# A change to a kernel

A Trainium2 kernel in Tile for eight cores. Each change is traced through the code before it is run; then its result is given, and at the end why.

## The inputs

From the reference program:

~~~python
kernel_name = 'mk_seq_postln_d1_jaxref_r8_513749'
_drawn_inputs = setup_float32
def setup_float32(seed: int=0):
    np.random.seed(seed)
    _w = jnp.asarray
    def _L0_attn_setup():
        import jax, jax.numpy as jnp
        import numpy as np
        import math
        FEATURE_DIM = 128
        NUM_HEADS = 16
        HEAD_SIZE = FEATURE_DIM // NUM_HEADS
        key = jax.random.key(0)
        ks = jax.random.split(key, 5)
        B, T, C = (4, 256, FEATURE_DIM)
        scale = 1.0 / math.sqrt(C)
        x = jax.random.normal(ks[0], (B, T, C), dtype=jnp.float32)
        W_qkv = jax.random.uniform(ks[1], (3 * C, C), jnp.float32, -scale, scale)
        b_qkv = jax.random.uniform(ks[2], (3 * C,), jnp.float32, -scale, scale)
        W_out = jax.random.uniform(ks[3], (C, C), jnp.float32, -scale, scale)
        b_out = jax.random.uniform(ks[4], (C,), jnp.float32, -scale, scale)
        return {'x': x, 'W_qkv': W_qkv, 'b_qkv': b_qkv, 'W_out': W_out, 'b_out': b_out}
    _L0_attn_in = _L0_attn_setup()
    def _L0_ffn_setup():
        import jax, jax.numpy as jnp
        import numpy as np
        NUM_EXPERTS = 8
        TOP_K = 2
        ROUTE_SCALE = 1.0
        DIM = 128
        HID = 128
        B, S = (2, 512)
        key = jax.random.key(0)
        ks = jax.random.split(key, 9)
        sc = 0.05
        return {'x': jax.random.normal(ks[0], (B, S, DIM), dtype=jnp.float32), 'gate_w': jax.random.normal(ks[1], (NUM_EXPERTS, DIM), dtype=jnp.float32) * sc, 'w1': jax.random.normal(ks[2], (NUM_EXPERTS, HID, DIM), dtype=jnp.float32) * sc, 'w2': jax.random.normal(ks[3], (NUM_EXPERTS, DIM, HID), dtype=jnp.float32) * sc, 'w3': jax.random.normal(ks[4], (NUM_EXPERTS, HID, DIM), dtype=jnp.float32) * sc, 'sw1': jax.random.normal(ks[5], (HID, DIM), dtype=jnp.float32) * sc, 'sw2': jax.random.normal(ks[6], (DIM, HID), dtype=jnp.float32) * sc, 'sw3': jax.random.normal(ks[7], (HID, DIM), dtype=jnp.float32) * sc, 'expert_bias': jnp.zeros((NUM_EXPERTS,), dtype=jnp.float32)}
    _L0_ffn_in = _L0_ffn_setup()
    _d = {'L0_attn_x': _L0_attn_in['x'], 'L0_attn_W_qkv': _L0_attn_in['W_qkv'], 'L0_attn_b_qkv': _L0_attn_in['b_qkv'], 'L0_attn_W_out': _L0_attn_in['W_out'], 'L0_attn_b_out': _L0_attn_in['b_out'], 'L0_ffn_gate_w': _L0_ffn_in['gate_w'], 'L0_ffn_w1': _L0_ffn_in['w1'], 'L0_ffn_w2': _L0_ffn_in['w2'], 'L0_ffn_w3': _L0_ffn_in['w3'], 'L0_ffn_sw1': _L0_ffn_in['sw1'], 'L0_ffn_sw2': _L0_ffn_in['sw2'], 'L0_ffn_sw3': _L0_ffn_in['sw3'], 'L0_ffn_expert_bias': _L0_ffn_in['expert_bias']}
    _x0 = _d['L0_attn_x']
    _d['L0_attn_x'] = jax.random.normal(jax.random.fold_in(jax.random.key(0), 1), (32, 256, 128), dtype=_x0.dtype)
    del _x0
    return _d
def setup_float32(seed=0):
    import zlib
    import numpy as np
    out = dict(_drawn_inputs(seed))
    spreads = {'L0_ffn_expert_bias': (0.0, 0.31)}
    factors = {'L0_ffn_gate_w': 2.791}
    for name, (base, spread) in spreads.items():
        noise = np.random.default_rng([zlib.crc32(name.encode()), seed]).standard_normal(out[name].shape)
        drawn = base * np.exp(spread * noise) if base else spread * noise
        out[name] = jnp.asarray(drawn.astype(out[name].dtype))
    for name, factor in factors.items():
        out[name] = (out[name] * factor).astype(out[name].dtype)
    return out
def setup_inputs():
    return {k: jnp.asarray(v).astype(jnp.bfloat16) for k, v in setup_float32(0).items()}
~~~

## The kernel

This version passes the check below.

~~~python
import contextlib
import ml_dtypes
import numpy as np
import concourse.bass as bass
from concourse import mybir
BF = mybir.dt.bfloat16
F32 = mybir.dt.float32
I32 = mybir.dt.int32
U32 = mybir.dt.uint32
ACTF = mybir.ActivationFunctionType
ALU = mybir.AluOpType
NB = 4
T = 256
NH = 16
EPS = 1e-5
GROUPS = [list(range(8))]
SCALE = float(8 ** -0.5)
def input_shard_spec():
    ax = ("core_a", "core_b", "hbm")
    return {
        "L0_attn_x": (ax, None, None),
        "L0_ffn_w1": (ax, None, None),
        "L0_ffn_w2": (ax, None, None),
        "L0_ffn_w3": (ax, None, None),
    }
def kernel(tc, ins, outs):
    nc = tc.nc
    out = outs[0]
    bf = ml_dtypes.bfloat16
    cen_d = nc.inline_tensor((np.eye(128) - 1.0 / 128).astype(bf), name="cen")
    hm = np.zeros((128, 4), np.float32)
    for p in range(128):
        hm[p, (p // 8) % 4] = 1.0
    iot = np.tile(np.arange(8, dtype=np.float32)[None, :], (128, 1))
    cst_d = nc.inline_tensor(np.concatenate([hm, iot], axis=1), name="cst")
    ident_d = nc.inline_tensor(np.eye(128).astype(bf), name="ident")
    es = contextlib.ExitStack()
    const = es.enter_context(tc.sbuf_pool(name="const", bufs=1))
    work = es.enter_context(tc.sbuf_pool(name="work", bufs=2))
    hpool = es.enter_context(tc.sbuf_pool(name="hp", bufs=3))
    ppool = es.enter_context(tc.sbuf_pool(name="pp", bufs=12))
    ps_s = es.enter_context(tc.psum_pool(name="ps_s", bufs=2))
    ps_av = es.enter_context(tc.psum_pool(name="ps_av", bufs=1))
    ps_m = es.enter_context(tc.psum_pool(name="ps_m", bufs=3))
    xv = ins["L0_attn_x"][:, :, :].rearrange("b (p t) c -> p b t c", t=2)
    xn = const.tile([128, NB, 2, 128], BF, name="xn")
    wqkv_n = const.tile([128, 3, 128], BF, name="wqkv_n")
    ident = const.tile([128, 128], BF, name="ident_sb")
    cst = const.tile([128, 12], F32, name="cst_sb")
    bcol = const.tile([128, 3], BF, name="bcol")
    nc.sync.dma_start(out=xn[:, 0], in_=xv[:, 0])
    nc.scalar.dma_start(out=wqkv_n[:], in_=ins["L0_attn_W_qkv"][:, :].rearrange("(a p) c -> p a c", p=128))
    nc.gpsimd.dma_start(out=ident[:], in_=ident_d[:, :])
    nc.gpsimd.dma_start(out=cst[:], in_=cst_d[:, :])
    bv = ins["L0_attn_b_qkv"][:].rearrange("(h t d) -> h d t", t=3, d=8)
    for i in range(3):
        nc.gpsimd.dma_start(out=bcol[:, i:i + 1], in_=bv[:, :, i].unsqueeze(2))
    nc.sync.dma_start(out=xn[:, 1:4], in_=xv[:, 1:4])
    wn = const.tile([128, 3, 2, 128], BF, name="wn")
    for i, n in enumerate(("w1", "w3", "w2")):
        nc.sync.dma_start(out=wn[:, i, 0, :], in_=ins["L0_ffn_" + n][0, :, :])
        nc.sync.dma_start(out=wn[:, i, 1, :], in_=ins["L0_ffn_s" + n][:, :])
    wo_n = const.tile([128, 128], BF, name="wo_n")
    nc.sync.dma_start(out=wo_n[:], in_=ins["L0_attn_W_out"][:, :])
    cen = const.tile([128, 128], BF, name="cen_sb")
    nc.sync.dma_start(out=cen[:], in_=cen_d[:, :])
    gw_n = const.tile([8, 128], BF, name="gw_n")
    nc.sync.dma_start(out=gw_n[:], in_=ins["L0_ffn_gate_w"][:, :])
    bocol = const.tile([128, 1], BF, name="bocol")
    nc.gpsimd.dma_start(out=bocol[:], in_=ins["L0_attn_b_out"][:].unsqueeze(1))
    ebias = const.tile([128, 8], BF, name="ebias")
    nc.gpsimd.dma_start(out=ebias[:], in_=ins["L0_ffn_expert_bias"][:].unsqueeze(0).to_broadcast([128, 8]))
    hmask, iota = cst[:, 0:4], cst[:, 4:12]
    nc.scalar.preload_act_table(ACTF.Exp)
    ones = const.tile([1, 128], BF, name="ones")
    nc.vector.memset(ones[:], 1.0)
    wT = const.tile([128, 3, 16, 8], BF, name="wT")
    xT = const.tile([128, NB, T], BF, name="xT")
    qT = const.tile([128, NB, T], BF, name="qT")
    kT = const.tile([128, NB, T], BF, name="kT")
    kM = const.tile([128, NB, 4, T], BF, name="kM")
    va = const.tile([128, NB, 2, NH, 9], BF, name="va")
    nc.gpsimd.memset(va[:], 1.0)
    wTf = wT[:].rearrange("p t h d -> p t (h d)")
    def transposes(dst_ps, srcs):
        for i, s in enumerate(srcs):
            nc.tensor.transpose(dst_ps[:, i, :], s, ident[:])
    def x_tr(b):
        pt = ps_m.tile([128, 2, 128], BF, name="pxt", tag="m")
        transposes(pt, [xn[:, b, 0, :], xn[:, b, 1, :]])
        nc.vector.tensor_copy(xT[:, b, :], pt[:].rearrange("p a b -> p (a b)"))
    def qk(b, head=False):
        pq = ps_m.tile([128, 2, T], F32, name="pq", tag="m")
        for i in (1, 0):
            nc.tensor.matmul(pq[:, i, :], wTf[:, i, :], xT[:, b, :], start=True, stop=True)
        if head:
            nc.scalar.activation(qT[:, b, :], pq[:, 0, :], ACTF.Identity, bias=bcolf[:, 0:1], scale=1.0)
        nc.vector.tensor_scalar(out=kT[:, b, :], in0=pq[:, 1, :], scalar1=bcolf[:, 1:2], scalar2=None, op0=ALU.add)
        if not head:
            nc.vector.tensor_scalar(out=qT[:, b, :], in0=pq[:, 0, :], scalar1=bcolf[:, 0:1], scalar2=None, op0=ALU.add)
        for j in range(4):
            eng = nc.vector if head else nc.gpsimd
            eng.tensor_scalar(out=kM[:, b, j, :], in0=kT[:, b, :], scalar1=hmask[:, j:j + 1], scalar2=None, op0=ALU.mult)
    def vproj(b):
        pv = ps_m.tile([128, 2, 128], F32, name="pv", tag="m")
        for t in range(2):
            nc.tensor.matmul(pv[:, t, :], xT[:, b, t * 128:(t + 1) * 128], wTf[:, 2, :], start=True, stop=True)
        nc.vector.tensor_copy(va[:, b, :, :, 0:8], pv[:].rearrange("p t (h d) -> p t h d", d=8))
    bcolf = const.tile([128, 3], F32, name="bcolf")
    x_tr(0)
    pw = ps_m.tile([128, 3, 128], BF, name="pw0", tag="m")
    transposes(pw, [wqkv_n[:, i, :] for i in range(3)])
    nc.scalar.copy(wT[:], pw[:].rearrange("p a c -> p (a c)").rearrange("p (h t d) -> p t h d", t=3, d=8))
    nc.vector.tensor_copy(bcolf[:], bcol[:])
    qk(0, head=True)
    wTo = const.tile([128, 3, 2, 128], BF, name="wTo")
    wTa = const.tile([128, 8, 3, 128], BF, name="wTa")
    woT = const.tile([128, 128], BF, name="woT")
    gT = const.tile([128, 8], BF, name="gT")
    brow = const.tile([1, 128], BF, name="brow")
    def weights1():
        for i in range(2):
            pw = ps_m.tile([128, 2, 128], BF, name="pw", tag="m")
            transposes(pw, [wn[:, i, 0, :], wn[:, i, 1, :]])
            nc.vector.tensor_copy(wTo[:, i], pw[:])
        pw = ps_m.tile([128, 3, 128], F32, name="pwc", tag="m")
        for k in range(2):
            nc.tensor.matmul(pw[:, k, :], wn[:, 2, k, :], cen[:], start=True, stop=True)
        nc.tensor.matmul(pw[:, 2, :], wo_n[:], cen[:], start=True, stop=True)
        nc.vector.tensor_copy(wTo[:, 2], pw[:, 0:2, :])
        nc.vector.tensor_copy(woT[:], pw[:, 2, :])
    def weights_gather():
        with tc.collective(replica_groups=GROUPS, shared_outs=[wTa[:]], sems=1) as cc:
            (recv,) = cc.sems
            inc = cc.remote_dma_broadcast_einops(wTa[:], wTc[:], remote_sem=recv, repeat="R p i c -> S p R i c")
            cc.wait_inc(recv, inc, acquire=[wTa[:]])
    wTc = const.tile([128, 3, 128], BF, name="wTc")
    def weights2():
        nc.gpsimd.tensor_copy(wTc[:], wTo[:, :, 0, :])
        pg = ps_m.tile([128, 8], BF, name="pgw", tag="m")
        nc.tensor.transpose(pg[:], gw_n[:], ident[0:8, 0:8])
        nc.vector.tensor_copy(gT[:], pg[:])
        pb = ps_m.tile([1, 128], F32, name="pbr", tag="m")
        nc.tensor.matmul(pb[:], bcol[:, 2:3], woT[:], start=True, stop=False)
        nc.tensor.matmul(pb[:], bocol[:], cen[:], start=False, stop=True)
        nc.vector.tensor_copy(brow[:], pb[:])
    def w_of(i, e):
        return wTa[:, e, i, :] if e < 8 else wTo[:, i, 1, :]
    pavs = {}
    def score_exp(b, s):
        j, i0 = s // 2, 2 * (s % 2)
        sc = ps_s.tile([128, 2, 2, T], F32, name="sc", tag="sc")
        for kt in range(2):
            for ii in range(2):
                i = i0 + ii
                nc.tensor.matmul(sc[:, ii, kt, :], kM[32 * i:32 * i + 32, b, j, kt * 128:(kt + 1) * 128],
                                 qT[32 * i:32 * i + 32, b, :], start=True, stop=True, tile_position=(32 * i, 0))
        pe = ppool.tile([128, 2, 2, T], BF, name="pe")
        nc.scalar.activation(pe[:], sc[:], ACTF.Exp, scale=SCALE)
        return pe
    def av_mm(b, s, pe):
        j, i0 = s // 2, 2 * (s % 2)
        if s == 0:
            pavs[b] = ps_av.tile([128, 2, NH, 9], F32, name="pav", tag="av")
        pav = pavs[b]
        for ii in range(2):
            h = 4 * (i0 + ii) + j
            for qt in range(2):
                for kt in range(2):
                    nc.tensor.matmul(pav[:, qt, h, :], pe[:, ii, kt, qt * 128:(qt + 1) * 128], va[:, b, kt, h, :],
                                     start=(kt == 0), stop=(kt == 1))
    x1 = const.tile([128, 8, 128], BF, name="x1")
    x1T = const.tile([128, NB, T], BF, name="x1T")
    sB = const.tile([128, 8, NB * T], BF, name="sB")
    ys = {}
    def rstd(var, n, eng):
        v = work.tile([128, n], F32, name=f"rv{n}")
        eng.tensor_scalar(out=v[:], in0=var, scalar1=EPS, scalar2=None, op0=ALU.add)
        y = work.tile([128, n], F32, name=f"ry{n}")
        eng.tensor_scalar(out=y[:].bitcast(I32), in0=v[:].bitcast(I32), scalar1=-0.5, scalar2=float(0x5F3759DF),
                          op0=ALU.mult, op1=ALU.add)
        t = work.tile([128, n], F32, name=f"rt{n}")
        for _ in range(3):
            eng.tensor_tensor(out=t[:], in0=y[:], in1=y[:], op=ALU.mult)
            eng.tensor_tensor(out=t[:], in0=t[:], in1=v[:], op=ALU.mult)
            eng.tensor_scalar(out=t[:], in0=t[:], scalar1=-0.5, scalar2=1.5, op0=ALU.mult, op1=ALU.add)
            eng.tensor_tensor(out=y[:], in0=y[:], in1=t[:], op=ALU.mult)
        return y
    def ln_stats(y_ps, n):
        st = work.tile([128, n, 6], F32, name=f"st{n}")
        mv = work.tile([128, n, 2], F32, name=f"mv{n}")
        for t in range(n):
            nc.vector.bn_stats(out=st[:, t, :], in_=y_ps[:, t, :])
            nc.vector.bn_aggr(out=mv[:, t, :], in_=st[:, t, :])
        return mv
    def ln_apply(y_ps, dst, rs, n):
        nc.vector.tensor_tensor(out=dst, in0=y_ps, in1=rs[:].unsqueeze(2).to_broadcast([128, n, 128]), op=ALU.mult)
    def post1(b):
        pav = pavs[b]
        rden = work.tile([128, 2, NH, 1], F32, name="rden")
        nc.vector.reciprocal(rden[:], pav[:, :, :, 8:9])
        av = work.tile([128, 2, NH, 8], BF, name="av")
        nc.vector.tensor_tensor(out=av[:], in0=pav[:, :, :, 0:8], in1=rden[:].to_broadcast([128, 2, NH, 8]), op=ALU.mult)
        pt = ps_m.tile([128, 2, 128], BF, name="pat", tag="m")
        transposes(pt, [av[:, t].rearrange("p h d -> p (h d)") for t in range(2)])
        avT = work.tile([128, 2, 128], BF, name="avT")
        nc.vector.tensor_copy(avT[:], pt[:])
        ys[b] = avT
    def post2(b, eng):
        avT = ys[b]
        py = ps_m.tile([128, 2, 128], F32, name="py", tag="m")
        for t in range(2):
            nc.tensor.matmul(py[:, t, :], xT[:, b, t * 128:(t + 1) * 128], cen[:], start=True, stop=False)
            nc.tensor.matmul(py[:, t, :], ones[:, 0:128], brow[:], start=False, stop=False)
            nc.tensor.matmul(py[:, t, :], avT[:, t, :], woT[:], start=False, stop=True)
        mv = ln_stats(py, 2)
        rs = rstd(mv[:, :, 1], 2, eng)
        ln_apply(py[:], x1[:, 2 * b:2 * b + 2, :], rs, 2)
    def post3(b):
        pt = ps_m.tile([128, 2, 128], BF, name="px1", tag="m")
        transposes(pt, [x1[:, 2 * b + t, :] for t in range(2)])
        nc.vector.tensor_copy(x1T[:, b, :], pt[:].rearrange("p a b -> p (a b)"))
    def routing(b0, nb):
        n = 2 * nb
        pg = ps_m.tile([128, n, 8], F32, name="pg", tag="m")
        for k in range(n):
            nc.tensor.matmul(pg[:, k, :], x1T[:, b0 + k // 2, (k % 2) * 128:(k % 2) * 128 + 128], gT[:], start=True, stop=True)
        sg = work.tile([128, n, 8], F32, name=f"sg{n}")
        nc.scalar.activation(sg[:], pg[:], ACTF.Tanh, scale=0.5)
        nc.vector.tensor_scalar(out=sg[:], in0=sg[:], scalar1=0.5, scalar2=0.5, op0=ALU.mult, op1=ALU.add)
        vb = work.tile([128, n, 8], F32, name=f"vb{n}")
        nc.vector.tensor_tensor(out=vb[:], in0=sg[:], in1=ebias[:].unsqueeze(1).to_broadcast([128, n, 8]), op=ALU.add)
        mx = work.tile([128, n, 8], F32, name=f"mx{n}")
        ix = work.tile([128, n, 8], U32, name=f"ix{n}")
        for t in range(n):
            nc.vector.max(mx[:, t, :], vb[:, t, :])
        for t in range(n):
            nc.vector.max_index(ix[:, t, :], mx[:, t, :], vb[:, t, :])
        mk = work.tile([128, 2, n, 8], F32, name=f"mk{n}")
        for c in range(2):
            nc.vector.tensor_tensor(out=mk[:, c], in0=iota.unsqueeze(1).to_broadcast([128, n, 8]),
                                    in1=ix[:, :, c:c + 1].to_broadcast([128, n, 8]), op=ALU.is_equal)
        nc.vector.tensor_tensor(out=mk[:, 0], in0=mk[:, 0], in1=mk[:, 1], op=ALU.add)
        ss = work.tile([128, n, 8], BF, name=f"ss{n}")
        nc.vector.tensor_tensor(out=ss[:], in0=mk[:, 0], in1=sg[:], op=ALU.mult)
        pst = ps_m.tile([8, n, 128], BF, name="pst", tag="m")
        for t in range(n):
            nc.tensor.transpose(pst[:, t, :], ss[:, t, :], ident[:])
        sT = work.tile([8, n, 128], BF, name=f"sT{n}")
        nc.vector.tensor_copy(sT[:], pst[:])
        for e in range(8):
            nc.sync.dma_start(out=sB[:, e, b0 * T:(b0 + nb) * T],
                              in_=sT[e:e + 1].rearrange("o a b -> o (a b)").unsqueeze(1).to_broadcast([1, 128, nb * T]))
    xs1 = const.tile([128, 8, NB * T], BF, name="xs1")
    xs2 = const.tile([128, 8, NB * T], BF, name="xs2")
    x1Tf = x1T[:].rearrange("p b t -> p (b t)")
    def scale_x(e, c0, n, eng2):
        sl = slice(c0, c0 + n)
        nc.vector.tensor_tensor(out=xs1[:, e, sl], in0=x1Tf[:, sl], in1=sB[:, e, sl], op=ALU.mult)
        eng2.tensor_tensor(out=xs2[:, e, sl], in0=xs1[:, e, sl], in1=sB[:, e, sl], op=ALU.mult)
    def xa(e, sl):
        return xs1[:, e, sl] if e < 8 else x1Tf[:, sl]
    def xb(e, sl):
        return xs2[:, e, sl] if e < 8 else x1Tf[:, sl]
    bs = const.tile([128, 9, 768], BF, name="bs")
    def b_pre(e, c0, n):
        pb = ps_m.tile([128, n], F32, name="pb", tag="m")
        nc.tensor.matmul(pb[:], w_of(1, e), xb(e, slice(c0, c0 + n)), start=True, stop=True)
        nc.vector.tensor_copy(bs[:, e, c0:c0 + n], pb[:])
    ot0 = const.tile([128, 6, 128], BF, name="ot0")
    ot1 = const.tile([128, 2, 128], BF, name="ot1")
    ev0 = const.tile([128, 8, 6, 128], BF, name="ev0")
    ev1 = const.tile([128, 8, 2, 128], BF, name="ev1")
    EORD = [8, 0, 1, 2, 3, 4, 5, 6, 7]
    fill = {k: [] for k in range(40)}
    def add(k, f, *a):
        fill[k].append((f, a))
    add(0, vproj, 0)
    for b in range(1, 4):
        add(2 * b - 2, x_tr, b)
        add(2 * b - 1, qk, b)
        add(2 * b, vproj, b)
    add(7, weights1)
    add(8, weights2)
    add(9, weights_gather)
    for b in range(3):
        add(8 * b + 9, post1, b)
        add(8 * b + 10, post2, b, nc.gpsimd)
        add(8 * b + 13, post3, b)
    add(22, routing, 0, 2)
    for e in range(8):
        add(25 + e // 2, scale_x, e, 0, 512, nc.gpsimd)
    for k, e in enumerate(EORD):
        add(26 + k // 2, b_pre, e, 0, 512)
    add(30, routing, 2, 1)
    pend = None
    for s in range(32):
        pe = score_exp(s // 8, s % 8)
        if pend is not None:
            av_mm(*pend)
        pend = (s // 8, s % 8, pe)
        for f, a in fill[s]:
            f(*a)
    av_mm(*pend)
    post1(3)
    for e in range(8):
        scale_x(e, 512, 256, nc.gpsimd)
    for e in EORD:
        b_pre(e, 512, 256)
    y0 = [ps_m.tile([128, 3, 128], F32, name="y0", tag="m") for _ in range(2)]
    for k, e in enumerate(EORD):
        pa = ps_s.tile([128, 768], F32, name="pa", tag="sc")
        nc.tensor.matmul(pa[:, 0:512], w_of(0, e), xa(e, slice(0, 512)), start=True, stop=True)
        nc.tensor.matmul(pa[:, 512:768], w_of(0, e), xa(e, slice(512, 768)), start=True, stop=True)
        sa = hpool.tile([128, 768], BF, name="sa")
        nc.scalar.activation(sa[:], pa[:], ACTF.Silu)
        hh = hpool.tile([128, 768], BF, name="hh")
        nc.vector.tensor_tensor(out=hh[:], in0=sa[:], in1=bs[:, e, :], op=ALU.mult)
        for t in range(6):
            nc.tensor.matmul(y0[t // 3][:, t % 3, :], hh[:, t * 128:(t + 1) * 128], w_of(2, e),
                             start=(k == 0 and t % 3 == 0), stop=False, skip_group_check=True)
        if k == 0:
            post2(3, nc.vector)
        if k == 2:
            post3(3)
            routing(3, 1)
    for t in range(6):
        nc.tensor.matmul(y0[t // 3][:, t % 3, :], x1Tf[:, t * 128:(t + 1) * 128], cen[:], start=False,
                         stop=(t % 3 == 2), skip_group_check=True)
    for g in range(2):
        mv = ln_stats(y0[g], 3)
        rs = rstd(mv[:, :, 1], 3, nc.gpsimd)
        ln_apply(y0[g][:], ot0[:, 3 * g:3 * g + 3, :], rs, 3)
    with tc.collective(replica_groups=GROUPS, shared_outs=[ev0[:]], sems=1) as cc:
        (recv,) = cc.sems
        inc = cc.remote_dma_broadcast_einops(ev0[:], ot0[:], remote_sem=recv, repeat="R p t c -> S p R t c")
        cc.wait_inc(recv, inc, acquire=[ev0[:]])
    ov = out[:, :, :].rearrange("(r b) (p t) c -> p r b (t c)", r=8, t=2)
    for b in range(3):
        nc.sync.dma_start(out=ov[:, :, b, :], in_=ev0[:, :, 2 * b:2 * b + 2, :].rearrange("p r t c -> p r (t c)"))
    y1 = ps_av.tile([128, 2, 128], F32, name="y1", tag="av")
    sl = slice(768, 1024)
    for k, e in enumerate(EORD):
        if e < 8:
            scale_x(e, 768, 256, nc.vector)
        pa = ps_s.tile([128, 2, 512], F32, name="pa1", tag="sc")
        nc.tensor.matmul(pa[:, 0, 0:256], w_of(0, e), xa(e, sl), start=True, stop=True)
        nc.tensor.matmul(pa[:, 1, 0:256], w_of(1, e), xb(e, sl), start=True, stop=True)
        sa = hpool.tile([128, 256], BF, name="sa1")
        nc.scalar.activation(sa[:], pa[:, 0, 0:256], ACTF.Silu)
        hh = hpool.tile([128, 256], BF, name="hh1")
        nc.vector.tensor_tensor(out=hh[:], in0=pa[:, 1, 0:256], in1=sa[:], op=ALU.mult)
        for t in range(2):
            nc.tensor.matmul(y1[:, t, :], hh[:, t * 128:(t + 1) * 128], w_of(2, e),
                             start=(k == 0 and t == 0), stop=False, skip_group_check=True)
    for t in range(2):
        nc.tensor.matmul(y1[:, t, :], x1Tf[:, 768 + t * 128:768 + (t + 1) * 128], cen[:], start=False,
                         stop=(t == 1), skip_group_check=True)
    mv = ln_stats(y1, 2)
    rs = rstd(mv[:, :, 1], 2, nc.vector)
    ln_apply(y1[:], ot1[:], rs, 2)
    with tc.collective(replica_groups=GROUPS, shared_outs=[ev1[:]], sems=1) as cc:
        (recv,) = cc.sems
        inc = cc.remote_dma_broadcast_einops(ev1[:], ot1[:], remote_sem=recv, repeat="R p t c -> S p R t c")
        cc.wait_inc(recv, inc, acquire=[ev1[:]])
    nc.sync.dma_start(out=ov[:, :, 3, :], in_=ev1[:].rearrange("p r t c -> p r (t c)"))
    es.close()
~~~

## The check

Each version is built for the chip and then run in the instruction-level simulator with its race detector on. The run must end, and the outputs must be finite and agree with the reference within bounds. A version can fail by a data race, a semaphore race, a deadlock, NaN or inf, wrong values, a read of memory that it has not written, or a refusal by the build. The simulator fills memory that was never written with NaN and refuses most reads of bytes that still belong to an earlier tile. Tile gives a tile its slot at its first write; tiles of one tag take their slots in the order in which the code first writes them, while other ready work may be reordered; a deadlock over slots is found when the kernel is built.

## Change 1, to the kernel above

~~~diff
--- before.py
+++ after.py
@@ -33,28 +33,27 @@
         hm[p, (p // 8) % 4] = 1.0
     iot = np.tile(np.arange(8, dtype=np.float32)[None, :], (128, 1))
     cst_d = nc.inline_tensor(np.concatenate([hm, iot], axis=1), name="cst")
-    ident_d = nc.inline_tensor(np.eye(128).astype(bf), name="ident")
     es = contextlib.ExitStack()
     const = es.enter_context(tc.sbuf_pool(name="const", bufs=1))
     work = es.enter_context(tc.sbuf_pool(name="work", bufs=2))
-    hpool = es.enter_context(tc.sbuf_pool(name="hp", bufs=3))
+    hpool = es.enter_context(tc.sbuf_pool(name="hp", bufs=4))
     ppool = es.enter_context(tc.sbuf_pool(name="pp", bufs=12))
-    ps_s = es.enter_context(tc.psum_pool(name="ps_s", bufs=2))
+    ps_s = es.enter_context(tc.psum_pool(name="ps_s", bufs=3))
     ps_av = es.enter_context(tc.psum_pool(name="ps_av", bufs=1))
-    ps_m = es.enter_context(tc.psum_pool(name="ps_m", bufs=3))
+    ps_m = es.enter_context(tc.psum_pool(name="ps_m", bufs=1))
+    ET = mybir.EngineType
+    es.enter_context(tc.manual_schedule(engines={ET.PE, ET.Activation}))
     xv = ins["L0_attn_x"][:, :, :].rearrange("b (p t) c -> p b t c", t=2)
     xn = const.tile([128, NB, 2, 128], BF, name="xn")
     wqkv_n = const.tile([128, 3, 128], BF, name="wqkv_n")
     ident = const.tile([128, 128], BF, name="ident_sb")
     cst = const.tile([128, 12], F32, name="cst_sb")
-    bcol = const.tile([128, 3], BF, name="bcol")
+    bcol = const.tile([128, 2], BF, name="bcol")
+    nc.scalar.dma_start(out=wqkv_n[:], in_=ins["L0_attn_W_qkv"][:, :].rearrange("(a p) c -> p a c", p=128))
     nc.sync.dma_start(out=xn[:, 0], in_=xv[:, 0])
-    nc.scalar.dma_start(out=wqkv_n[:], in_=ins["L0_attn_W_qkv"][:, :].rearrange("(a p) c -> p a c", p=128))
-    nc.gpsimd.dma_start(out=ident[:], in_=ident_d[:, :])
-    nc.gpsimd.dma_start(out=cst[:], in_=cst_d[:, :])
     bv = ins["L0_attn_b_qkv"][:].rearrange("(h t d) -> h d t", t=3, d=8)
-    for i in range(3):
-        nc.gpsimd.dma_start(out=bcol[:, i:i + 1], in_=bv[:, :, i].unsqueeze(2))
+    nc.sync.dma_start(out=bcol[:, 0:1], in_=bv[:, :, 0].unsqueeze(2))
+    nc.sync.dma_start(out=cst[:], in_=cst_d[:, :])
     nc.sync.dma_start(out=xn[:, 1:4], in_=xv[:, 1:4])
     wn = const.tile([128, 3, 2, 128], BF, name="wn")
     for i, n in enumerate(("w1", "w3", "w2")):
@@ -66,6 +65,11 @@
     nc.sync.dma_start(out=cen[:], in_=cen_d[:, :])
     gw_n = const.tile([8, 128], BF, name="gw_n")
     nc.sync.dma_start(out=gw_n[:], in_=ins["L0_ffn_gate_w"][:, :])
+    onesq = const.tile([128, 128], BF, name="onesq")
+    nc.gpsimd.memset(onesq[:], 1.0)
+    nc.gpsimd.affine_select(out=ident[:], in_=onesq[:], pattern=[[1, 128]], compare_op=ALU.is_equal, fill=0.0,
+                            base=0, channel_multiplier=-1)
+    nc.gpsimd.dma_start(out=bcol[:, 1:2], in_=bv[:, :, 2].unsqueeze(2))
     bocol = const.tile([128, 1], BF, name="bocol")
     nc.gpsimd.dma_start(out=bocol[:], in_=ins["L0_attn_b_out"][:].unsqueeze(1))
     ebias = const.tile([128, 8], BF, name="ebias")
@@ -89,40 +93,44 @@
         pt = ps_m.tile([128, 2, 128], BF, name="pxt", tag="m")
         transposes(pt, [xn[:, b, 0, :], xn[:, b, 1, :]])
         nc.vector.tensor_copy(xT[:, b, :], pt[:].rearrange("p a b -> p (a b)"))
-    def qk(b, head=False):
+    def masks(b, src, js):
+        for j in js:
+            nc.vector.tensor_scalar(out=kM[:, b, j, :], in0=src, scalar1=hmask[:, j:j + 1], scalar2=None, op0=ALU.mult)
+    def qk(b):
         pq = ps_m.tile([128, 2, T], F32, name="pq", tag="m")
         for i in (1, 0):
             nc.tensor.matmul(pq[:, i, :], wTf[:, i, :], xT[:, b, :], start=True, stop=True)
-        if head:
-            nc.scalar.activation(qT[:, b, :], pq[:, 0, :], ACTF.Identity, bias=bcolf[:, 0:1], scale=1.0)
-        nc.vector.tensor_scalar(out=kT[:, b, :], in0=pq[:, 1, :], scalar1=bcolf[:, 1:2], scalar2=None, op0=ALU.add)
-        if not head:
-            nc.vector.tensor_scalar(out=qT[:, b, :], in0=pq[:, 0, :], scalar1=bcolf[:, 0:1], scalar2=None, op0=ALU.add)
-        for j in range(4):
-            eng = nc.vector if head else nc.gpsimd
-            eng.tensor_scalar(out=kM[:, b, j, :], in0=kT[:, b, :], scalar1=hmask[:, j:j + 1], scalar2=None, op0=ALU.mult)
+        nc.vector.tensor_copy(kT[:, b, :], pq[:, 1, :])
+        nc.vector.tensor_scalar(out=qT[:, b, :], in0=pq[:, 0, :], scalar1=bqf[:, 0:1], scalar2=None, op0=ALU.add)
+        masks(b, kT[:, b, :], range(4))
     def vproj(b):
         pv = ps_m.tile([128, 2, 128], F32, name="pv", tag="m")
         for t in range(2):
             nc.tensor.matmul(pv[:, t, :], xT[:, b, t * 128:(t + 1) * 128], wTf[:, 2, :], start=True, stop=True)
         nc.vector.tensor_copy(va[:, b, :, :, 0:8], pv[:].rearrange("p t (h d) -> p t h d", d=8))
-    bcolf = const.tile([128, 3], F32, name="bcolf")
+    bqf = const.tile([128, 1], F32, name="bqf")
+    nc.vector.tensor_copy(bqf[:], bcol[:, 0:1])
     x_tr(0)
-    pw = ps_m.tile([128, 3, 128], BF, name="pw0", tag="m")
-    transposes(pw, [wqkv_n[:, i, :] for i in range(3)])
-    nc.scalar.copy(wT[:], pw[:].rearrange("p a c -> p (a c)").rearrange("p (h t d) -> p t h d", t=3, d=8))
-    nc.vector.tensor_copy(bcolf[:], bcol[:])
-    qk(0, head=True)
+    pw0 = ps_s.tile([128, 3, 128], BF, name="pw0", tag="sc")
+    transposes(pw0, [wqkv_n[:, i, :] for i in range(3)])
+    nc.scalar.copy(wT[:], pw0[:].rearrange("p a c -> p (a c)").rearrange("p (h t d) -> p t h d", t=3, d=8))
+    pqh = ps_s.tile([128, 2, 512], F32, name="pqh", tag="sc")
+    for i in (1, 0):
+        nc.tensor.matmul(pqh[:, i, 0:T], wTf[:, i, :], xT[:, 0, :], start=True, stop=True)
+    nc.vector.tensor_copy(kT[:, 0, :], pqh[:, 1, 0:T])
+    nc.scalar.activation(qT[:, 0, :], pqh[:, 0, 0:T], ACTF.Identity, bias=bqf[:, 0:1], scale=1.0)
+    masks(0, kT[:, 0, :], range(4))
     wTo = const.tile([128, 3, 2, 128], BF, name="wTo")
+    wTc = const.tile([128, 3, 128], BF, name="wTc")
     wTa = const.tile([128, 8, 3, 128], BF, name="wTa")
     woT = const.tile([128, 128], BF, name="woT")
     gT = const.tile([128, 8], BF, name="gT")
     brow = const.tile([1, 128], BF, name="brow")
-    def weights1():
-        for i in range(2):
-            pw = ps_m.tile([128, 2, 128], BF, name="pw", tag="m")
-            transposes(pw, [wn[:, i, 0, :], wn[:, i, 1, :]])
-            nc.vector.tensor_copy(wTo[:, i], pw[:])
+    def weights_tr(i):
+        pw = ps_m.tile([128, 2, 128], BF, name="pw", tag="m")
+        transposes(pw, [wn[:, i, 0, :], wn[:, i, 1, :]])
+        nc.vector.tensor_copy(wTo[:, i], pw[:])
+    def weights_mm():
         pw = ps_m.tile([128, 3, 128], F32, name="pwc", tag="m")
         for k in range(2):
             nc.tensor.matmul(pw[:, k, :], wn[:, 2, k, :], cen[:], start=True, stop=True)
@@ -130,41 +138,39 @@
         nc.vector.tensor_copy(wTo[:, 2], pw[:, 0:2, :])
         nc.vector.tensor_copy(woT[:], pw[:, 2, :])
     def weights_gather():
+        nc.gpsimd.tensor_copy(wTc[:], wTo[:, :, 0, :])
         with tc.collective(replica_groups=GROUPS, shared_outs=[wTa[:]], sems=1) as cc:
             (recv,) = cc.sems
             inc = cc.remote_dma_broadcast_einops(wTa[:], wTc[:], remote_sem=recv, repeat="R p i c -> S p R i c")
             cc.wait_inc(recv, inc, acquire=[wTa[:]])
-    wTc = const.tile([128, 3, 128], BF, name="wTc")
-    def weights2():
-        nc.gpsimd.tensor_copy(wTc[:], wTo[:, :, 0, :])
+    def weights_g():
         pg = ps_m.tile([128, 8], BF, name="pgw", tag="m")
         nc.tensor.transpose(pg[:], gw_n[:], ident[0:8, 0:8])
         nc.vector.tensor_copy(gT[:], pg[:])
         pb = ps_m.tile([1, 128], F32, name="pbr", tag="m")
-        nc.tensor.matmul(pb[:], bcol[:, 2:3], woT[:], start=True, stop=False)
+        nc.tensor.matmul(pb[:], bcol[:, 1:2], woT[:], start=True, stop=False)
         nc.tensor.matmul(pb[:], bocol[:], cen[:], start=False, stop=True)
         nc.vector.tensor_copy(brow[:], pb[:])
     def w_of(i, e):
         return wTa[:, e, i, :] if e < 8 else wTo[:, i, 1, :]
     pavs = {}
-    def score_exp(b, s):
-        j, i0 = s // 2, 2 * (s % 2)
-        sc = ps_s.tile([128, 2, 2, T], F32, name="sc", tag="sc")
+    def scores(b, j):
+        tl = [ps_s.tile([128, 2, 2, T], F32, name="sc", tag="sc") for _ in range(2)]
         for kt in range(2):
-            for ii in range(2):
-                i = i0 + ii
-                nc.tensor.matmul(sc[:, ii, kt, :], kM[32 * i:32 * i + 32, b, j, kt * 128:(kt + 1) * 128],
+            for i in range(4):
+                nc.tensor.matmul(tl[i // 2][:, i % 2, kt, :], kM[32 * i:32 * i + 32, b, j, kt * 128:(kt + 1) * 128],
                                  qT[32 * i:32 * i + 32, b, :], start=True, stop=True, tile_position=(32 * i, 0))
+        return tl
+    def expo(sc):
         pe = ppool.tile([128, 2, 2, T], BF, name="pe")
         nc.scalar.activation(pe[:], sc[:], ACTF.Exp, scale=SCALE)
         return pe
-    def av_mm(b, s, pe):
-        j, i0 = s // 2, 2 * (s % 2)
-        if s == 0:
+    def av_mm(b, j, half, pe):
+        if j == 0 and half == 0:
             pavs[b] = ps_av.tile([128, 2, NH, 9], F32, name="pav", tag="av")
         pav = pavs[b]
         for ii in range(2):
-            h = 4 * (i0 + ii) + j
+            h = 4 * (2 * half + ii) + j
             for qt in range(2):
                 for kt in range(2):
                     nc.tensor.matmul(pav[:, qt, h, :], pe[:, ii, kt, qt * 128:(qt + 1) * 128], va[:, b, kt, h, :],
@@ -172,7 +178,7 @@
     x1 = const.tile([128, 8, 128], BF, name="x1")
     x1T = const.tile([128, NB, T], BF, name="x1T")
     sB = const.tile([128, 8, NB * T], BF, name="sB")
-    ys = {}
+    avTs, yss, rss = {}, {}, {}
     def rstd(var, n, eng):
         v = work.tile([128, n], F32, name=f"rv{n}")
         eng.tensor_scalar(out=v[:], in0=var, scalar1=EPS, scalar2=None, op0=ALU.add)
@@ -180,47 +186,64 @@
         eng.tensor_scalar(out=y[:].bitcast(I32), in0=v[:].bitcast(I32), scalar1=-0.5, scalar2=float(0x5F3759DF),
                           op0=ALU.mult, op1=ALU.add)
         t = work.tile([128, n], F32, name=f"rt{n}")
-        for _ in range(3):
+        for _ in range(2):
             eng.tensor_tensor(out=t[:], in0=y[:], in1=y[:], op=ALU.mult)
-            eng.tensor_tensor(out=t[:], in0=t[:], in1=v[:], op=ALU.mult)
-            eng.tensor_scalar(out=t[:], in0=t[:], scalar1=-0.5, scalar2=1.5, op0=ALU.mult, op1=ALU.add)
-            eng.tensor_tensor(out=y[:], in0=y[:], in1=t[:], op=ALU.mult)
+            if eng is nc.vector:
+                eng.scalar_tensor_tensor(out=t[:], in0=t[:], scalar=-0.5, in1=v[:], op0=ALU.mult, op1=ALU.mult)
+                eng.scalar_tensor_tensor(out=y[:], in0=t[:], scalar=1.5, in1=y[:], op0=ALU.add, op1=ALU.mult)
+            else:
+                eng.tensor_tensor(out=t[:], in0=t[:], in1=v[:], op=ALU.mult)
+                eng.tensor_scalar(out=t[:], in0=t[:], scalar1=-0.5, scalar2=1.5, op0=ALU.mult, op1=ALU.add)
+                eng.tensor_tensor(out=y[:], in0=y[:], in1=t[:], op=ALU.mult)
         return y
     def ln_stats(y_ps, n):
         st = work.tile([128, n, 6], F32, name=f"st{n}")
         mv = work.tile([128, n, 2], F32, name=f"mv{n}")
         for t in range(n):
             nc.vector.bn_stats(out=st[:, t, :], in_=y_ps[:, t, :])
+        for t in range(n):
             nc.vector.bn_aggr(out=mv[:, t, :], in_=st[:, t, :])
         return mv
-    def ln_apply(y_ps, dst, rs, n):
-        nc.vector.tensor_tensor(out=dst, in0=y_ps, in1=rs[:].unsqueeze(2).to_broadcast([128, n, 128]), op=ALU.mult)
-    def post1(b):
+    def ln_apply(eng, y, dst, rs, n):
+        eng.tensor_tensor(out=dst, in0=y, in1=rs[:].unsqueeze(2).to_broadcast([128, n, 128]), op=ALU.mult)
+    avs = {}
+    def post0(b):
         pav = pavs[b]
         rden = work.tile([128, 2, NH, 1], F32, name="rden")
         nc.vector.reciprocal(rden[:], pav[:, :, :, 8:9])
         av = work.tile([128, 2, NH, 8], BF, name="av")
         nc.vector.tensor_tensor(out=av[:], in0=pav[:, :, :, 0:8], in1=rden[:].to_broadcast([128, 2, NH, 8]), op=ALU.mult)
+        avs[b] = av
+    def post1(b):
+        av = avs[b]
         pt = ps_m.tile([128, 2, 128], BF, name="pat", tag="m")
         transposes(pt, [av[:, t].rearrange("p h d -> p (h d)") for t in range(2)])
         avT = work.tile([128, 2, 128], BF, name="avT")
         nc.vector.tensor_copy(avT[:], pt[:])
-        ys[b] = avT
-    def post2(b, eng):
-        avT = ys[b]
+        avTs[b] = avT
+    def post2(b, last=False):
+        avT = avTs[b]
         py = ps_m.tile([128, 2, 128], F32, name="py", tag="m")
         for t in range(2):
             nc.tensor.matmul(py[:, t, :], xT[:, b, t * 128:(t + 1) * 128], cen[:], start=True, stop=False)
             nc.tensor.matmul(py[:, t, :], ones[:, 0:128], brow[:], start=False, stop=False)
             nc.tensor.matmul(py[:, t, :], avT[:, t, :], woT[:], start=False, stop=True)
         mv = ln_stats(py, 2)
-        rs = rstd(mv[:, :, 1], 2, eng)
-        ln_apply(py[:], x1[:, 2 * b:2 * b + 2, :], rs, 2)
+        dst = x1[:, 2 * b:2 * b + 2, :]
+        if last:
+            rs = rstd(mv[:, :, 1], 2, nc.vector)
+            ln_apply(nc.vector, py[:], dst, rs, 2)
+        else:
+            yc = work.tile([128, 2, 128], F32, name="yc")
+            nc.vector.tensor_copy(yc[:], py[:])
+            rs = rstd(mv[:, :, 1], 2, nc.gpsimd)
+            ln_apply(nc.gpsimd, yc[:], dst, rs, 2)
     def post3(b):
         pt = ps_m.tile([128, 2, 128], BF, name="px1", tag="m")
         transposes(pt, [x1[:, 2 * b + t, :] for t in range(2)])
         nc.vector.tensor_copy(x1T[:, b, :], pt[:].rearrange("p a b -> p (a b)"))
-    def routing(b0, nb):
+    rt = {}
+    def routing1(b0, nb):
         n = 2 * nb
         pg = ps_m.tile([128, n, 8], F32, name="pg", tag="m")
         for k in range(n):
@@ -243,6 +266,10 @@
         nc.vector.tensor_tensor(out=mk[:, 0], in0=mk[:, 0], in1=mk[:, 1], op=ALU.add)
         ss = work.tile([128, n, 8], BF, name=f"ss{n}")
         nc.vector.tensor_tensor(out=ss[:], in0=mk[:, 0], in1=sg[:], op=ALU.mult)
+        rt[b0] = ss
+    def routing2(b0, nb):
+        n = 2 * nb
+        ss = rt[b0]
         pst = ps_m.tile([8, n, 128], BF, name="pst", tag="m")
         for t in range(n):
             nc.tensor.transpose(pst[:, t, :], ss[:, t, :], ident[:])
@@ -252,116 +279,156 @@
             nc.sync.dma_start(out=sB[:, e, b0 * T:(b0 + nb) * T],
                               in_=sT[e:e + 1].rearrange("o a b -> o (a b)").unsqueeze(1).to_broadcast([1, 128, nb * T]))
     xs1 = const.tile([128, 8, NB * T], BF, name="xs1")
-    xs2 = const.tile([128, 8, NB * T], BF, name="xs2")
     x1Tf = x1T[:].rearrange("p b t -> p (b t)")
-    def scale_x(e, c0, n, eng2):
-        sl = slice(c0, c0 + n)
-        nc.vector.tensor_tensor(out=xs1[:, e, sl], in0=x1Tf[:, sl], in1=sB[:, e, sl], op=ALU.mult)
-        eng2.tensor_tensor(out=xs2[:, e, sl], in0=xs1[:, e, sl], in1=sB[:, e, sl], op=ALU.mult)
+    def scale_x(e, sl, eng):
+        eng.tensor_tensor(out=xs1[:, e, sl], in0=x1Tf[:, sl], in1=sB[:, e, sl], op=ALU.mult)
     def xa(e, sl):
         return xs1[:, e, sl] if e < 8 else x1Tf[:, sl]
-    def xb(e, sl):
-        return xs2[:, e, sl] if e < 8 else x1Tf[:, sl]
-    bs = const.tile([128, 9, 768], BF, name="bs")
-    def b_pre(e, c0, n):
+    bs = const.tile([128, 9, NB * T], BF, name="bs")
+    def b_evac(e, sl, pb):
+        if e < 8:
+            nc.vector.tensor_tensor(out=bs[:, e, sl], in0=pb, in1=sB[:, e, sl], op=ALU.mult)
+        else:
+            nc.vector.tensor_copy(bs[:, e, sl], pb)
+    SA, SBs, SC = slice(0, 512), slice(512, 768), slice(768, 1024)
+    done_b = set()
+    def b_pre(e, sl):
+        n = sl.stop - sl.start
         pb = ps_m.tile([128, n], F32, name="pb", tag="m")
-        nc.tensor.matmul(pb[:], w_of(1, e), xb(e, slice(c0, c0 + n)), start=True, stop=True)
-        nc.vector.tensor_copy(bs[:, e, c0:c0 + n], pb[:])
-    ot0 = const.tile([128, 6, 128], BF, name="ot0")
-    ot1 = const.tile([128, 2, 128], BF, name="ot1")
-    ev0 = const.tile([128, 8, 6, 128], BF, name="ev0")
-    ev1 = const.tile([128, 8, 2, 128], BF, name="ev1")
+        nc.tensor.matmul(pb[:], w_of(1, e), xa(e, sl), start=True, stop=True)
+        b_evac(e, sl, pb[:])
+        done_b.add((e, sl.start))
     EORD = [8, 0, 1, 2, 3, 4, 5, 6, 7]
     fill = {k: [] for k in range(40)}
     def add(k, f, *a):
         fill[k].append((f, a))
     add(0, vproj, 0)
-    for b in range(1, 4):
-        add(2 * b - 2, x_tr, b)
-        add(2 * b - 1, qk, b)
-        add(2 * b, vproj, b)
-    add(7, weights1)
-    add(8, weights2)
-    add(9, weights_gather)
+    add(0, x_tr, 1)
+    add(1, qk, 1)
+    add(1, x_tr, 2)
+    add(2, vproj, 1)
+    add(2, qk, 2)
+    add(2, x_tr, 3)
+    add(3, vproj, 2)
+    add(4, qk, 3)
+    add(5, vproj, 3)
+    add(3, weights_tr, 0)
+    add(3, weights_tr, 1)
+    add(3, weights_mm)
+    add(4, weights_gather)
+    add(5, weights_g)
     for b in range(3):
-        add(8 * b + 9, post1, b)
-        add(8 * b + 10, post2, b, nc.gpsimd)
-        add(8 * b + 13, post3, b)
-    add(22, routing, 0, 2)
+        add(4 * b + 4, post0, b)
+        add(4 * b + 5, post1, b)
+        add(4 * b + 6, post2, b)
+        add(4 * b + 9, post3, b)
+    add(10, routing1, 0, 1)
+    add(12, routing2, 0, 1)
+    add(14, routing1, 1, 1)
+    add(15, routing2, 1, 1)
+    def sc_xs(b):
+        for e in range(8):
+            scale_x(e, slice(b * T, b * T + T), nc.gpsimd)
+    add(13, sc_xs, 0)
+    scs = {0: scores(0, 0)}
+    prev = None
+    for p in range(16):
+        b, j = p // 4, p % 4
+        pe0 = expo(scs[p][0])
+        if prev is not None:
+            av_mm(*prev)
+        for f, a in fill[p]:
+            f(*a)
+        pe1 = expo(scs[p][1])
+        if p < 15:
+            scs[p + 1] = scores((p + 1) // 4, (p + 1) % 4)
+        av_mm(b, j, 0, pe0)
+        prev = (b, j, 1, pe1)
+    av_mm(*prev)
+    post0(3)
+    sc_xs(1)
+    yacc = ps_s.tile([128, 2, 4, 128], F32, name="yacc", tag="sc")
+    yC = None
+    started = set()
+    def unit1(e, sl):
+        n = sl.stop - sl.start
+        tl = ps_s.tile([128, 2, 512], F32, name="un", tag="sc")
+        nc.tensor.matmul(tl[:, 0, 0:n], w_of(0, e), xa(e, sl), start=True, stop=True)
+        sa = hpool.tile([128, n], BF, name=f"sa{n}")
+        nc.scalar.activation(sa[:], tl[:, 0, 0:n], ACTF.Silu)
+        if (e, sl.start) not in done_b:
+            nc.tensor.matmul(tl[:, 1, 0:n], w_of(1, e), xa(e, sl), start=True, stop=True)
+            b_evac(e, sl, tl[:, 1, 0:n])
+        hh = hpool.tile([128, n], BF, name=f"hh{n}")
+        nc.vector.tensor_tensor(out=hh[:], in0=sa[:], in1=bs[:, e, sl], op=ALU.mult)
+        return e, sl, hh
+    def unit2(u, y, key):
+        e, sl, hh = u
+        n = (sl.stop - sl.start) // 128
+        for t in range(n):
+            nc.tensor.matmul(y[:, t, :], hh[:, t * 128:(t + 1) * 128], w_of(2, e),
+                             start=key not in started, stop=False, skip_group_check=True)
+            started.add(key)
+    def resid(sl, y):
+        n = (sl.stop - sl.start) // 128
+        for t in range(n):
+            nc.tensor.matmul(y[:, t, :], x1Tf[:, sl.start + t * 128:sl.start + (t + 1) * 128], cen[:], start=False,
+                             stop=(t == n - 1), skip_group_check=True)
+    ot = const.tile([128, 8, 128], BF, name="ot")
+    ev0 = const.tile([128, 8, 4, 128], BF, name="ev0")
+    ev1 = const.tile([128, 8, 2, 128], BF, name="ev1")
+    ev2 = const.tile([128, 8, 2, 128], BF, name="ev2")
+    ov = out[:, :, :].rearrange("(r b) (p t) c -> p r b (t c)", r=8, t=2)
+    def ln2(y, t0, n, eng):
+        mv = ln_stats(y, n)
+        rs = rstd(mv[:, :, 1], n, eng)
+        ln_apply(nc.vector, y, ot[:, t0:t0 + n, :], rs, n)
+    def send(ev, t0, n):
+        with tc.collective(replica_groups=GROUPS, shared_outs=[ev[:]], sems=1) as cc:
+            (recv,) = cc.sems
+            inc = cc.remote_dma_broadcast_einops(ev[:], ot[:, t0:t0 + n, :], remote_sem=recv, repeat="R p t c -> S p R t c")
+            cc.wait_inc(recv, inc, acquire=[ev[:]])
+        for b in range(n // 2):
+            nc.sync.dma_start(out=ov[:, :, t0 // 2 + b, :], in_=ev[:, :, 2 * b:2 * b + 2, :].rearrange("p r t c -> p r (t c)"))
+    yA, yB = yacc[:, 0], yacc[:, 1, 0:2]
+    chain = {2: [(post1, 3)], 3: [(post2, 3, True)], 6: [(post3, 3), (routing1, 2, 1)], 7: [(routing2, 2, 1)],
+             8: [(routing1, 3, 1)], }
+    pu = None
+    for k, e in enumerate(EORD):
+        u = unit1(e, SA)
+        if pu:
+            unit2(pu, yA, "A")
+        pu = u
+        for f, *a in chain.get(k, ()):
+            f(*a)
+    unit2(pu, yA, "A")
+    resid(SA, yA)
+    ln2(yA, 0, 4, nc.gpsimd)
+    send(ev0, 0, 4)
+    routing2(3, 1)
     for e in range(8):
-        add(25 + e // 2, scale_x, e, 0, 512, nc.gpsimd)
+        scale_x(e, SBs, nc.vector)
+    pu = None
     for k, e in enumerate(EORD):
-        add(26 + k // 2, b_pre, e, 0, 512)
-    add(30, routing, 2, 1)
-    pend = None
-    for s in range(32):
-        pe = score_exp(s // 8, s % 8)
-        if pend is not None:
-            av_mm(*pend)
-        pend = (s // 8, s % 8, pe)
-        for f, a in fill[s]:
-            f(*a)
-    av_mm(*pend)
-    post1(3)
+        u = unit1(e, SBs)
+        if pu:
+            unit2(pu, yB, "B")
+        pu = u
+    unit2(pu, yB, "B")
+    resid(SBs, yB)
+    ln2(yB, 4, 2, nc.gpsimd)
+    send(ev1, 4, 2)
     for e in range(8):
-        scale_x(e, 512, 256, nc.gpsimd)
-    for e in EORD:
-        b_pre(e, 512, 256)
-    y0 = [ps_m.tile([128, 3, 128], F32, name="y0", tag="m") for _ in range(2)]
+        scale_x(e, SC, nc.vector)
+    yC = ps_av.tile([128, 2, 128], F32, name="yC", tag="av")
+    pu = None
     for k, e in enumerate(EORD):
-        pa = ps_s.tile([128, 768], F32, name="pa", tag="sc")
-        nc.tensor.matmul(pa[:, 0:512], w_of(0, e), xa(e, slice(0, 512)), start=True, stop=True)
-        nc.tensor.matmul(pa[:, 512:768], w_of(0, e), xa(e, slice(512, 768)), start=True, stop=True)
-        sa = hpool.tile([128, 768], BF, name="sa")
-        nc.scalar.activation(sa[:], pa[:], ACTF.Silu)
-        hh = hpool.tile([128, 768], BF, name="hh")
-        nc.vector.tensor_tensor(out=hh[:], in0=sa[:], in1=bs[:, e, :], op=ALU.mult)
-        for t in range(6):
-            nc.tensor.matmul(y0[t // 3][:, t % 3, :], hh[:, t * 128:(t + 1) * 128], w_of(2, e),
-                             start=(k == 0 and t % 3 == 0), stop=False, skip_group_check=True)
-        if k == 0:
-            post2(3, nc.vector)
-        if k == 2:
-            post3(3)
-            routing(3, 1)
-    for t in range(6):
-        nc.tensor.matmul(y0[t // 3][:, t % 3, :], x1Tf[:, t * 128:(t + 1) * 128], cen[:], start=False,
-                         stop=(t % 3 == 2), skip_group_check=True)
-    for g in range(2):
-        mv = ln_stats(y0[g], 3)
-        rs = rstd(mv[:, :, 1], 3, nc.gpsimd)
-        ln_apply(y0[g][:], ot0[:, 3 * g:3 * g + 3, :], rs, 3)
-    with tc.collective(replica_groups=GROUPS, shared_outs=[ev0[:]], sems=1) as cc:
-        (recv,) = cc.sems
-        inc = cc.remote_dma_broadcast_einops(ev0[:], ot0[:], remote_sem=recv, repeat="R p t c -> S p R t c")
-        cc.wait_inc(recv, inc, acquire=[ev0[:]])
-    ov = out[:, :, :].rearrange("(r b) (p t) c -> p r b (t c)", r=8, t=2)
-    for b in range(3):
-        nc.sync.dma_start(out=ov[:, :, b, :], in_=ev0[:, :, 2 * b:2 * b + 2, :].rearrange("p r t c -> p r (t c)"))
-    y1 = ps_av.tile([128, 2, 128], F32, name="y1", tag="av")
-    sl = slice(768, 1024)
-    for k, e in enumerate(EORD):
-        if e < 8:
-            scale_x(e, 768, 256, nc.vector)
-        pa = ps_s.tile([128, 2, 512], F32, name="pa1", tag="sc")
-        nc.tensor.matmul(pa[:, 0, 0:256], w_of(0, e), xa(e, sl), start=True, stop=True)
-        nc.tensor.matmul(pa[:, 1, 0:256], w_of(1, e), xb(e, sl), start=True, stop=True)
-        sa = hpool.tile([128, 256], BF, name="sa1")
-        nc.scalar.activation(sa[:], pa[:, 0, 0:256], ACTF.Silu)
-        hh = hpool.tile([128, 256], BF, name="hh1")
-        nc.vector.tensor_tensor(out=hh[:], in0=pa[:, 1, 0:256], in1=sa[:], op=ALU.mult)
-        for t in range(2):
-            nc.tensor.matmul(y1[:, t, :], hh[:, t * 128:(t + 1) * 128], w_of(2, e),
-                             start=(k == 0 and t == 0), stop=False, skip_group_check=True)
-    for t in range(2):
-        nc.tensor.matmul(y1[:, t, :], x1Tf[:, 768 + t * 128:768 + (t + 1) * 128], cen[:], start=False,
-                         stop=(t == 1), skip_group_check=True)
-    mv = ln_stats(y1, 2)
-    rs = rstd(mv[:, :, 1], 2, nc.vector)
-    ln_apply(y1[:], ot1[:], rs, 2)
-    with tc.collective(replica_groups=GROUPS, shared_outs=[ev1[:]], sems=1) as cc:
-        (recv,) = cc.sems
-        inc = cc.remote_dma_broadcast_einops(ev1[:], ot1[:], remote_sem=recv, repeat="R p t c -> S p R t c")
-        cc.wait_inc(recv, inc, acquire=[ev1[:]])
-    nc.sync.dma_start(out=ov[:, :, 3, :], in_=ev1[:].rearrange("p r t c -> p r (t c)"))
+        u = unit1(e, SC)
+        if pu:
+            unit2(pu, yC[:], "C")
+        pu = u
+    unit2(pu, yC[:], "C")
+    resid(SC, yC[:])
+    ln2(yC[:], 6, 2, nc.vector)
+    send(ev2, 6, 2)
     es.close()
~~~

### Trace

1. Hunks, in order.
   - Pools: `hp` goes to 4, `ps_s` to 3, `ps_m` to 1; `manual_schedule` covers PE and Activation; `ident_d` is dropped.
   - Loads: `bcol` shrinks to two columns (q, v); `ident` is now built by `affine_select` from `onesq`.
   - Head: `qk` loses the k bias; `pw0` and `pqh` move to tag `sc`; `bcolf` becomes `bqf`.
   - Weights: split into `weights_tr`, `weights_mm`, `weights_gather` and `weights_g`.
   - Attention: `scores`, `expo` and `av_mm` work on pairs, so the main loop has 16 trips instead of 32.
   - LN: two Newton steps, and a GpSimd path through `yc`.
   - Post and routing: `post0` and `routing1`/`routing2` are split; `xs2` is gone; `b_evac` multiplies by `sB`.
   - Schedule: new `fill` numbers, a new `chain`, units over `SA`, `SBs`, `SC`, accumulators `yacc` and `yC`, and three sends.

2. PSUM space. A `ps_s` slot holds `[128,2,2,256]` F32, which is 4096 bytes or 2 banks; 3 slots make 6 banks. `pav` is 2*16*9*4 = 1152 bytes, one bank. The largest `m` tile, `pq`, is 2*256*4 = 2048 bytes, one bank. The sum is 6+1+1 = 8, exactly what the Trainium skill gives per partition.

3. Head operands. `bqf` is copied from `bcol[:, 0:1]`, written by the sync DMA of `bv[:, :, 0]`. Column 1 is filled from `bv[:, :, 2]`, the v bias, and read as `bcol[:, 1:2]` in `weights_g`. `ident` selects `onesq` where column minus partition equals 0, else 0.0, which is the identity. The missing k bias adds q·bk, constant over the keys of one query, and softmax cancels it. These values stay right.

4. Are row tiles ever in one bank in `scores`? The destination is `tl[i // 2][:, i % 2, kt, :]`. The `i % 2` step is 2*256*4 = 2048 bytes, one bank, so i = 0..3 use four different banks. Both `kt` writes of one bank come from the same row tile.

5. Slots of tag `sc` under fixed PE order. `pw0` takes slot 0, `pqh` slot 1, and `scores(0,0)` takes slot 2 and then slot 0 once `nc.scalar.copy(wT...)` has read `pw0`. At trip p, `expo(scs[p][0])` and `expo(scs[p][1])` both precede `scores` for p+1 in the code. The second new tile waits only on an activation already issued. No cycle forms there.

6. The single `av` slot. At p = 4 the order is `av_mm(*prev)` (the last of batch 0), then `post0(0)` from `fill[4]`, then `av_mm(1,0,0,...)`, which first-writes the next `pav`. The slot's reader stands before its next writer. For batch 3, `post0(3)` follows the loop and `yC` comes much later.

7. Single `m` slot: each user ends in a vector copy, an arithmetic read or the Tanh of `routing1`. Tanh stands on Activation between `expo` calls whose inputs PE has already produced, or after the current unit's `Silu`. Nothing needed to release a slot sits behind the next PE write to it.

8. Now the `fill` numbers against the loop `for p in range(16)`. The batch loop gives:
   - b = 0: `post0` 4, `post1` 5, `post2` 6, `post3` 9.
   - b = 1: `post0` 8, `post1` 9, `post2` 10, `post3` 13.
   - b = 2: `post0` 12, `post1` 13, `post2` 14, `post3` 4*2+9 = 17.

   `fill` has keys 0..39, so key 17 is accepted silently. The loop visits only 0..15. Is key 17 run anywhere else? The only consumer is `for f, a in fill[p]`, so `post3(2)` is not called from it.

9. Could another call cover batch 2? After the loop come `post0(3)`, `sc_xs(1)` and `chain`. The chain holds `(post1, 3)`, `(post2, 3, True)`, `(post3, 3)`, `(routing1, 2, 1)`, `(routing2, 2, 1)` and `(routing1, 3, 1)`. There is `post3` for batch 3 and none for batch 2. The only writer of `x1T` is `nc.vector.tensor_copy(x1T[:, b, :], ...)` in `post3`. Bytes `x1T[:, 2, :]`, columns 512..767 of `x1Tf`, are therefore never written. `x1[:, 4:6, :]` is computed by `post2(2)` but never transposed.

10. Who reads them? First in code, `routing1(2, 1)` at k = 6: `x1T[:, b0 + k // 2, ...]` with b0 = 2 and k = 0, 1 feeds `pg`. Later `scale_x(e, SBs, nc.vector)` reads `x1Tf[:, 512:768]`, unit e = 8 reads it through `xa`, and `resid(SBs, yB)` reads it as the stationary operand. `x1T` is one tile in `const`, written only by `post3`, so there is no earlier content of batch 2 under that name. Batch 2 of every core meets the unwritten bytes.

11. The rest, briefly. `sc_xs(0)` at 13 follows `routing2(0,1)` at 12; `sc_xs(1)` follows `routing2(1,1)` at 15; `x1T[:, 1]` is written at 13, before 14. `yacc` puts `yA` and `yB` in separate banks, each started once through `started`. Its slot leaves two for `un`, and each `un` is freed by `Silu` and `b_evac`. `b_pre` is never called, so `done_b` is empty and every unit computes its b half itself. (W3·xs1)·sB equals the former W3·xs2. GpSimd's `ln_apply` reads `yc`, which is in SBUF, so its lack of PSUM access is respected.

12. Weighing. Space, slots and operands closed. The skipped `post3(2)` is certain on every schedule. The matmul of `routing1(2, 1)` would read x1T columns that nothing wrote; NaN in the outputs would be only the consequence. The forecast is a failure by a read of never-written memory, with NaN as the next likeliest label.

Verdict before the run: it reads memory that it has not written, or goes out of bounds (chance of passing: 3 in 100).

### Result

The version read memory that it had not written, or went out of bounds.

~~~text
concourse.bass_interp.WorkerFailure: Worker process crashed during simulation: 1 (exit code 1), 2 (exit code 1), 3 (exit code 1), 4 (exit code 1), 5 (exit code 1), 6 (exit code 1), 7 (exit code 1), 8 (exit code 1)
Worker 1 raised RuntimeError: Attempt to read data for sbuf tensor x1T_185 (id: 33) accessed memory that's uninitialized
(The other workers' errors are in this exception's `raised`, and on stderr.)
~~~

## Trying a fix

Steps 8 and 9 of the trace found this fault: the message's uninitialized `x1T_185` is the `x1T` whose batch 2 bytes lack the `post3(2)` stranded at key 17. A repair must issue it before `routing1(2, 1)`; `chain` at key 1 does so, after `post2(2)`.

~~~diff
--- before.py
+++ after.py
@@ -392,5 +392,5 @@
             nc.sync.dma_start(out=ov[:, :, t0 // 2 + b, :], in_=ev[:, :, 2 * b:2 * b + 2, :].rearrange("p r t c -> p r (t c)"))
     yA, yB = yacc[:, 0], yacc[:, 1, 0:2]
-    chain = {2: [(post1, 3)], 3: [(post2, 3, True)], 6: [(post3, 3), (routing1, 2, 1)], 7: [(routing2, 2, 1)],
+    chain = {1: [(post3, 2)], 2: [(post1, 3)], 3: [(post2, 3, True)], 6: [(post3, 3), (routing1, 2, 1)], 7: [(routing2, 2, 1)],
              8: [(routing1, 3, 1)], }
     pu = None
~~~

With `post3(2)` at key 1, all four batches of `x1T` are written before their readers in the code. The added `px1` tile uses the single `m` slot between `pst` and `pat`, and a vector copy releases it; `x1[:, 4:6, :]` depends on no later PE work. No space is added. The remaining risk is a fault in the three sends or the accumulators that the early stop hid; none shows in the code. Chance of passing: 88 in 100.

The patched version passed the check.

The pass confirms that the one missing call was the fault the check met, and that the three sends and the accumulators, which the forecast left open, hold in it; the patched version was not run on a chip. The patch cures the fault and keeps the whole change. Key 17 of `fill` still holds a dead `post3(2)`; mending the number in `add(4 * b + 9, post3, b)` is another place, untested.

## Why change 1 failed

The deciding rule is the check's: most reads of memory that the version has not written are refused, these reads of `x1T` among them. Before the change, `add(8 * b + 13, post3, b)` gave 13, 21 and 29, all inside `for s in range(32)`, so every queued call ran.

A run on a chip would go wrong too: routing, the experts and `resid(SBs, yB)` for batch 2 would use whatever those bytes held, so the code settles that its output is wrong.

The trace in hindsight. Step 8 decided it with 4*2+9 = 17, and step 9 ruled out every other caller. Step 10 named `routing1(2, 1)` as the first reader in the code; the message names only the buffer, so that reader stays likely.

Steps 2, 4, 5 and 6 hold on a recount: 6+1+1 = 8 banks, the `i % 2` step of `scores` is 2048 bytes, and `pav` is 1152 bytes. The patched version keeps that space, those slots and the `av` order, so those doubts are settled for the check. The trace named no second fault, and the run showed none.

To carry over. When work is queued under computed slot numbers and the consuming loop is shortened, evaluate each number for the last index and compare it with the loop's range, then find another caller for any entry left over.
